# A change to a kernel

A Trainium2 kernel in Tile for eight cores. Each change is traced through the code before it is run; then its result is given, and at the end why.

## The inputs

From the reference program:

~~~python
kernel_name = 'mk_adj_resnorm_d2_adj_r2_3860de'
~~~

The reference program's inputs, by name, type and shape, before any split over the cores:

~~~text
x: bfloat16 [64, 128, 128]
adj: bfloat16 [128, 128]
L0_gnn_Wg0: bfloat16 [128, 128]
L0_gnn_bg0: bfloat16 [128]
L0_gnn_Wg1: bfloat16 [128, 128]
L0_gnn_bg1: bfloat16 [128]
L0_gnn_Wih: bfloat16 [4, 512, 128]
L0_gnn_Whh: bfloat16 [4, 512, 128]
L0_gnn_bih: bfloat16 [4, 512]
L0_gnn_bhh: bfloat16 [4, 512]
L1_gnn_W: bfloat16 [128, 384]
~~~

## The kernel

This version passes the check below.

~~~python
import numpy as np
from contextlib import ExitStack
import concourse.bass as bass
import concourse.tile as tile
from concourse import mybir
from concourse.libnrt import PhysicalAddress, get_dma_mask_from_physical, logical_to_physical_core_id
BF = mybir.dt.bfloat16
F32 = mybir.dt.float32
ACT = mybir.ActivationFunctionType
ALU = mybir.AluOpType
AX = mybir.AxisListType
NB = 8
GB = 2
NG = NB // GB
EPS = 1e-5
BIG = 1.0e30
STAG = 1.5
NAT = (1, 0, 3, 2)
def input_shard_spec():
    return {"x": (("core_a", "core_b", "hbm"), None, None)}
def _targets(arm):
    r = arm.logical % 8
    dst_phys = logical_to_physical_core_id(arm.logical - r, arm.node_id_4)
    return r, dst_phys
def kernel(tc, ins, outs):
    nc = tc.nc
    x, adj = ins["x"], ins["adj"]
    Wih, Whh = ins["L0_gnn_Wih"], ins["L0_gnn_Whh"]
    bih, bhh = ins["L0_gnn_bih"], ins["L0_gnn_bhh"]
    W = ins["L1_gnn_W"]
    out = outs[0]
    es = ExitStack()
    with es:
        cst = es.enter_context(tc.tile_pool(name="cst", bufs=1))
        wk = es.enter_context(tc.tile_pool(name="wk", bufs=3))
        psL = es.enter_context(tc.tile_pool(name="psL", bufs=1, space=bass.MemoryType.PSUM))
        psM = es.enter_context(tc.tile_pool(name="psM", bufs=4, space=bass.MemoryType.PSUM))
        def mps(name, dt=F32):
            return psM.tile([128, 512 if dt == F32 else 1024], dt, name=name, tag="misc")
        def gps(g, name):
            return psL.tile([128, 512], F32, name=name, tag=f"gate{g}")
        nc.scalar.preload_act_table(ACT.Sigmoid)
        adj_s = cst.tile([128, 128], BF, name="adj_s")
        xn = [cst.tile([128, GB, 128], BF, name=f"xn{g}") for g in range(NG)]
        wg = cst.tile([128, 2, 128], BF, name="wg")
        bgb = cst.tile([128, 2, 128], BF, name="bgb")
        biasT = cst.tile([128, 4, 128], BF, name="biasT")
        wihn = [cst.tile([128, 4, 128], BF, name=f"wihn{p}") for p in range(4)]
        whhn = [cst.tile([128, 4, 128], BF, name=f"whhn{p}") if p else None for p in range(4)]
        wn = cst.tile([128, 384], BF, name="wn")
        def ld_x(g, eng):
            eng.dma_start(xn[g][:], x[g * GB:(g + 1) * GB].rearrange("b t d -> t b d"))
        nc.vector.memset(biasT[:], 0.0)
        nc.sync.dma_start(adj_s[:], adj[:, :])
        nc.scalar.dma_start(wg[:, 0, :], ins["L0_gnn_Wg0"][:, :])
        ld_x(0, nc.sync)
        nc.scalar.dma_start(bgb[:, 0, :], ins["L0_gnn_bg0"][:].partition_broadcast(128))
        nc.sync.dma_start(wihn[0][:], Wih[0].rearrange("(q s) d -> q s d", s=4))
        nc.scalar.dma_start(wg[:, 1, :], ins["L0_gnn_Wg1"][:, :])
        ld_x(1, nc.sync)
        nc.scalar.dma_start(bgb[:, 1, :], ins["L0_gnn_bg1"][:].partition_broadcast(128))
        ld_x(2, nc.sync)
        nc.scalar.dma_start(biasT[0:4], bih[:, :].rearrange("p (g h) -> g p h", g=4))
        ld_x(3, nc.sync)
        nc.scalar.dma_start(biasT[4:8], bhh[:, :].rearrange("p (g h) -> g p h", g=4))
        for p in range(1, 4):
            nc.sync.dma_start(wihn[p][:], Wih[p].rearrange("(q s) d -> q s d", s=4))
            nc.sync.dma_start(whhn[p][:], Whh[p].rearrange("(q s) d -> q s d", s=4))
        nc.sync.dma_start(wn[:], W[:, :])
        ident = cst.tile([128, 128], BF, name="ident")
        nc.gpsimd.memset(ident[:], 0.0)
        nc.gpsimd.affine_select(out=ident[:], in_=ident[:], compare_op=ALU.not_equal, fill=1.0, base=0,
                                pattern=[[-1, 128]], channel_multiplier=1)
        sel = cst.tile([128, 4], BF, name="sel")
        for j in range(4):
            nc.vector.tensor_add(sel[:, j:j + 1], ident[:, NAT[j]:NAT[j] + 1], ident[:, NAT[j] + 4:NAT[j] + 5])
        hmask = cst.tile([128, 4], BF, name="hmask")
        nc.vector.tensor_reduce(hmask[:], ident[:].rearrange("p (h e) -> p h e", h=4), axis=AX.X, op=ALU.max)
        mh = cst.tile([128, 2], F32, name="mh")
        nc.vector.memset(mh[:], -0.5)
        vaug = [cst.tile([128, GB, 4, 33], BF, name=f"vaug{g}") for g in range(NG)]
        for g in range(NG):
            nc.gpsimd.memset(vaug[g][:, :, :, 32:33], 1.0)
        gath = [nc.dram_tensor(f"gath{g}", [7, GB, 128, 128], BF) for g in range(NG)]
        adjT = cst.tile([128, 128], BF, name="adjT")
        pt = mps("padj", BF)
        nc.tensor.transpose(pt[:, :128], adj_s[:], ident[:])
        nc.vector.tensor_copy(adjT[:], pt[:, :128])
        mb = cst.tile([128, 128], BF, name="mb")
        nc.vector.tensor_scalar(mb[:], adj_s[:], 0.0, BIG, op0=ALU.is_equal, op1=ALU.mult)
        wT = [cst.tile([128, 8, 128], BF, name=f"wT{p}") for p in range(4)]
        def prep_w(p):
            for half, src in enumerate((wihn[p], whhn[p]) if p else (wihn[p],)):
                pw = mps(f"pw{p}{half}", BF)
                for j in range(4):
                    nc.tensor.transpose(pw[:, j * 128:(j + 1) * 128], src[:, j, :], ident[:])
                cp = nc.scalar.copy if half == 0 else nc.vector.tensor_copy
                cp(wT[p][:, half * 4:half * 4 + 4, :].rearrange("k g (a s) -> k g a s", s=4),
                   pw[:, :512].rearrange("k (s g a) -> k g a s", s=4, g=4))
        hT = [cst.tile([128, GB, 128], BF, name=f"hT{g}") for g in range(NG)]
        GW = GB * 128
        def gcn(g):
            adjB = adjT[:].unsqueeze(1).broadcast_to([128, GB, 128])
            z = gps(g, f"z{g}")
            for b in range(GB):
                nc.tensor.matmul(z[:, b * 128:(b + 1) * 128], lhsT=xn[g][:, b, :], rhs=adjT[:], start=True, stop=True)
            zT = wk.tile([128, GW], BF, name="zT")
            nc.vector.tensor_copy(zT[:], z[:, :GW])
            h1 = mps(f"h1{g}")
            nc.tensor.matmul(h1[:, :GW], lhsT=wg[:, 0, :], rhs=zT[:], start=True, stop=False)
            nc.tensor.matmul(h1[:, :GW].rearrange("q (b t) -> q b t", b=GB), lhsT=bgb[:, 0, :], rhs=adjB, start=False, stop=True)
            h1T = wk.tile([128, GW], BF, name="h1T")
            nc.scalar.activation(h1T[:], h1[:, :GW], ACT.Relu)
            u2 = gps(g, f"u2{g}")
            for b in range(GB):
                nc.tensor.matmul(u2[:, b * 128:(b + 1) * 128], lhsT=h1T[:, b * 128:(b + 1) * 128], rhs=wg[:, 1, :], start=True, stop=True)
            u2n = wk.tile([128, GW], BF, name="u2n")
            nc.vector.tensor_copy(u2n[:], u2[:, :GW])
            h2 = mps(f"h2{g}")
            nc.tensor.matmul(h2[:, :GW].rearrange("q (b t) -> q b t", b=GB), lhsT=bgb[:, 1, :], rhs=adjB, start=True, stop=False, skip_group_check=True)
            for b in range(GB):
                nc.tensor.matmul(h2[:, b * 128:(b + 1) * 128], lhsT=u2n[:, b * 128:(b + 1) * 128], rhs=adjT[:], start=False, stop=True, skip_group_check=True)
            nc.scalar.activation(hT[g][:].rearrange("q b t -> q (b t)"), h2[:, :GW], ACT.Relu)
        last_act = [None]
        def lstm_level(g, p):
            nw = 128 // p
            N = GB * nw
            h = hT[g]
            def xs(t):
                return h[:, :, 0:nw * p].rearrange("q b (k p) -> q b k p", p=p)[:, :, :, t]
            def seg(ap):
                return ap.rearrange("q (b k) -> q b k", b=GB)
            hprev = None
            A = wk.tile([128, 5 * N], BF, name=f"A{g}", tag=f"A{g}", bufs=2)
            for t in range(p):
                first, lastt = t == 0, t == p - 1
                lo = 1 if first else 0
                ps = psL.tile([128, 512], F32, name=f"ps{g}_{p}_{t}", tag=f"gate{g}")
                if p == 1:
                    ps2 = mps(f"psg{g}")
                    spans = [(ps, [1, 2]), (ps2, [3])]
                else:
                    spans = [(ps, list(range(lo, 4)))]
                where = {}
                for tl, gates in spans:
                    n = len(gates)
                    nc.tensor.matmul(tl[:, :n * N].rearrange("q (a n) -> q a n", a=n), lhsT=biasT[:, p - 1, :],
                                     rhs=sel[:, gates[0]:gates[0] + n].unsqueeze(2).broadcast_to([128, n, N]),
                                     start=True, stop=False, skip_group_check=True)
                    for k, j in enumerate(gates):
                        dst = tl[:, k * N:(k + 1) * N]
                        where[j] = (tl, k)
                        nc.tensor.matmul(seg(dst), lhsT=wT[p - 1][:, NAT[j], :], rhs=xs(t), start=False, stop=first, skip_group_check=True)
                if not first:
                    for j in range(4):
                        tl, k = where[j]
                        nc.tensor.matmul(tl[:, k * N:(k + 1) * N], lhsT=wT[p - 1][:, 4 + NAT[j], :], rhs=hprev[:], start=False, stop=True, skip_group_check=True)
                tl, k = where[lo]
                nc.scalar.activation(A[:, lo * N:3 * N], tl[:, k * N:(k + 3 - lo) * N], ACT.Sigmoid)
                tl, k = where[3]
                nc.scalar.activation(A[:, 4 * N:], tl[:, k * N:(k + 1) * N], ACT.Tanh)
                if lastt:
                    ctile = wk.tile([128, N], BF, name=f"C{g}", tag=f"C{g}", bufs=2)
                    C = ctile[:]
                else:
                    An = wk.tile([128, 5 * N], BF, name=f"A{g}", tag=f"A{g}", bufs=2)
                    C = An[:, 3 * N:4 * N]
                if first:
                    nc.vector.tensor_mul(C, A[:, N:2 * N], A[:, 4 * N:])
                else:
                    P = wk.tile([128, 2 * N], BF, name=f"P{g}", tag=f"P{g}", bufs=2)
                    nc.vector.tensor_mul(P[:], A[:, 0:2 * N], A[:, 3 * N:])
                    nc.vector.tensor_add(C, P[:, :N], P[:, N:])
                T = wk.tile([128, N], BF, name=f"T{g}", tag=f"T{g}", bufs=2)
                last_act[0] = nc.scalar.activation(T[:], C, ACT.Tanh)
                if lastt:
                    nc.vector.tensor_mul(xs(p - 1), seg(A[:, 2 * N:3 * N]), seg(T[:]))
                else:
                    hprev = wk.tile([128, N], BF, name=f"H{g}", tag=f"H{g}", bufs=2)
                    nc.vector.tensor_mul(hprev[:], A[:, 2 * N:3 * N], T[:])
                    A = An
                yield
        def stats(src, g, nm):
            st = wk.tile([128, GB, 6], F32, name=f"st{nm}")
            mv = wk.tile([128, GB, 2], F32, name=f"mv{nm}")
            for b in range(GB):
                nc.vector.bn_stats(st[:, b, :], src(b))
                nc.vector.bn_aggr(mv[:, b, :], st[:, b, :])
            ve = wk.tile([128, GB], F32, name=f"ve{nm}")
            rs = wk.tile([128, GB], F32, name=f"rs{nm}")
            nc.gpsimd.tensor_scalar(ve[:], mv[:, :, 1], EPS, None, op0=ALU.add)
            nc.gpsimd.tensor_tensor(rs[:], ve[:], mh[:, :GB], op=ALU.pow)
            return mv, rs
        scale = 1.0 / float(np.sqrt(32.0))
        wqT = cst.tile([128, 2, 128], BF, name="wqT")
        wqz = cst.tile([128, 4, 128], BF, name="wqz")
        Mh = cst.tile([128, 4, 128], BF, name="Mh")
        def prep_qk():
            pq = mps("pq", BF)
            nc.tensor.transpose(pq[:, 0:128], wn[:, 0:128], ident[:])
            nc.tensor.transpose(pq[:, 128:256], wn[:, 128:256], ident[:])
            nc.vector.tensor_copy(wqT[:].rearrange("q a b -> q (a b)"), pq[:, :256])
            nc.vector.tensor_mul(wqz[:], wqT[:, 0, :].unsqueeze(1).broadcast_to([128, 4, 128]),
                                 hmask[:].unsqueeze(2).broadcast_to([128, 4, 128]))
            pm = mps("pm")
            for h in range(4):
                nc.tensor.matmul(pm[:, h * 128:(h + 1) * 128], lhsT=wqz[:, h, :], rhs=wqT[:, 1, :], start=True, stop=True)
            nc.vector.tensor_scalar(Mh[:].rearrange("q a b -> q (a b)"), pm[:], -scale, None, op0=ALU.mult)
        x1 = [cst.tile([128, GB, 128], BF, name=f"x1{g}") for g in range(NG)]
        x1T = [cst.tile([128, GB, 128], BF, name=f"x1T{g}") for g in range(NG)]
        Gt = [cst.tile([128, 4, GB, 128], BF, name=f"Gt{g}") for g in range(NG)]
        mn = [cst.tile([128, GB * 4], F32, name=f"mn{g}") for g in range(NG)]
        ot = [cst.tile([128, GB, 128], BF, name=f"ot{g}") for g in range(NG)]
        spt = {}
        def pre_attn(g):
            xh = gps(g, f"xh{g}")
            xv = xh[:, :GW].rearrange("q (b d) -> q b d", b=GB)
            nc.tensor.matmul(xv, lhsT=ident[:], rhs=xn[g][:], start=True, stop=False, skip_group_check=True)
            for b in range(GB):
                nc.tensor.matmul(xv[:, b, :], lhsT=hT[g][:, b, :], rhs=ident[:], start=False, stop=True, skip_group_check=True)
            mv, rs = stats(lambda b: xv[:, b, :], g, "a")
            yield
            for b in range(GB):
                nc.vector.tensor_scalar(x1[g][:, b, :], xv[:, b, :], mv[:, b, 0:1], rs[:, b:b + 1], op0=ALU.subtract, op1=ALU.mult)
            pt = mps(f"pt{g}", BF)
            for b in range(GB):
                nc.tensor.transpose(pt[:, b * 128:(b + 1) * 128], x1[g][:, b, :], ident[:])
            nc.vector.tensor_copy(x1T[g][:].rearrange("q a b -> q (a b)"), pt[:, :GW])
            yield
            for hh in range(2):
                gp = mps(f"gp{g}{hh}")
                for k in range(2):
                    nc.tensor.matmul(gp[:, k * GW:(k + 1) * GW], lhsT=Mh[:, hh * 2 + k, :], rhs=x1T[g][:].rearrange("q a b -> q (a b)"), start=True, stop=True)
                dst = Gt[g][:, hh * 2:hh * 2 + 2].rearrange("q a b c -> q (a b c)")
                if g == NG - 1 and hh == 1:
                    nc.scalar.copy(dst, gp[:])
                else:
                    nc.vector.tensor_copy(dst, gp[:])
            vp = gps(g, f"vp{g}")
            for b in range(GB):
                nc.tensor.matmul(vp[:, b * 128:(b + 1) * 128], lhsT=x1T[g][:, b, :], rhs=wn[:, 256:384], start=True, stop=True)
            nc.scalar.copy(vaug[g][:, :, :, 0:32], vp[:, :GW].rearrange("q (b h e) -> q b h e", b=GB, h=4))
            yield
        def attn(g):
            op = None
            for b in range(GB):
                sp = gps(g, f"sp{g}{b}")
                sv = sp[:].rearrange("q (h j) -> q h j", h=4)
                nc.tensor.matmul(sv, lhsT=ident[:], rhs=mb[:].unsqueeze(1).broadcast_to([128, 4, 128]),
                                 start=True, stop=False, skip_group_check=True)
                for h in range(4):
                    nc.tensor.matmul(sv[:, h, :], lhsT=Gt[g][:, h, b, :], rhs=x1T[g][:, b, :], start=False, stop=True, skip_group_check=True)
                nc.vector.tensor_reduce(mn[g][:, b * 4:(b + 1) * 4], sv, axis=AX.X, op=ALU.min)
                pn = wk.tile([128, 4, 128], BF, name="pn", bufs=4)
                for h in range(4):
                    e = nc.scalar.activation(pn[:, h, :], sv[:, h, :], ACT.Exp, scale=-1.0, bias=mn[g][:, b * 4 + h:b * 4 + h + 1])
                    tc.add_manual_dep(e.ins, last_act[0].ins.name, mybir.DependencyInfo(mybir.DependencyClass.NoSync, mybir.DependencyReason.DATA), reason="table")
                tp = mps(f"tp{g}{b}", BF)
                for h in range(4):
                    nc.tensor.transpose(tp[:, h * 128:(h + 1) * 128], pn[:, h, :], ident[:])
                pT = wk.tile([128, 512], BF, name="pT", bufs=4)
                nc.vector.tensor_copy(pT[:], tp[:, :512])
                if b == 0:
                    op = mps(f"op{g}")
                    ov = op[:, :GB * 132].rearrange("q (b h e) -> q b h e", b=GB, h=4)
                for h in range(4):
                    nc.tensor.matmul(ov[:, b, h, :], lhsT=pT[:, h * 128:(h + 1) * 128], rhs=vaug[g][:, b, h, :], start=True, stop=True, skip_group_check=True)
            rc = wk.tile([128, GB, 4], F32, name="rc")
            nc.vector.reciprocal(rc[:], ov[:, :, :, 32])
            y = wk.tile([128, GB, 128], BF, name="y")
            nc.vector.tensor_mul(y[:].rearrange("q b (h e) -> q b h e", h=4), ov[:, :, :, 0:32], rc[:].unsqueeze(3).broadcast_to([128, GB, 4, 32]))
            y2 = wk.tile([128, GB, 128], BF, name="y2")
            eng = nc.gpsimd if g < NG - 1 else nc.vector
            eng.tensor_add(y2[:], y[:], x1[g][:])
            mv, rs = stats(lambda b: y2[:, b, :], g, "b")
            for b in range(GB):
                eng.tensor_scalar(ot[g][:, b, :], y2[:, b, :], mv[:, b, 0:1], rs[:, b:b + 1], op0=ALU.subtract, op1=ALU.mult)
        gcn(0)
        prep_w(0)
        gcn(1)
        prep_w(1)
        gcn(2)
        gcn(3)
        prep_w(2)
        prep_w(3)
        def lstm(g):
            for p in range(1, 5):
                yield from lstm_level(g, p)
            yield from pre_attn(g)
            while True:
                yield
        gens = [lstm(g) for g in range(NG)]
        for k, g in sorted((k + STAG * g, g) for g in range(NG) for k in range(14)):
            next(gens[g])
            if k == 4 and g == 0:
                prep_qk()
        with tc.collective(replica_groups=[list(range(8))], shared_outs=[t[:, :, :, :] for t in gath], sems=NG) as cc:
            for g in range(NG):
                attn(g)
                orow = out[:, :, :].rearrange("(r b) t d -> t r b d", r=8)
                nc.sync.dma_start(orow[:, 0, g * GB:(g + 1) * GB, :], ot[g][:])
                for arm in tc.SwitchCoreId([mybir.EngineType.Pool, mybir.EngineType.SP]):
                    r, dst = _targets(arm)
                    pa = PhysicalAddress.from_phys(dst, node_id=arm.node_id_4)
                    mask = get_dma_mask_from_physical(arm.pa.phys, dst)
                    if r == 0:
                        if g == 0:
                            cc.wait_entry_barrier(synchronizes=[gath[0][:, :, :, :]])
                        inc = 0
                        for k in range(1, 8):
                            src = logical_to_physical_core_id(arm.logical + k, arm.node_id_4)
                            inc += bin(get_dma_mask_from_physical(src, dst)).count("1")
                        cc.wait_inc(cc.sems[g], inc, acquire=[gath[g][:, :, :, :]])
                        nc.sync.dma_start(out[:, :, :].rearrange("(r b) t d -> r b t d", r=8)[1:8, g * GB:(g + 1) * GB], gath[g][:, :, :, :])
                    else:
                        cc.remote_dma(gath[g][r - 1].rearrange("b t d -> t b d"), ot[g][:], remote_sem=cc.sems[g],
                                      pid=pa.pnc, routing_id=pa.rid, dma_engine_mask=mask)
~~~

## The check

Each version is built for the chip and then run in the instruction-level simulator with its race detector on. The run must end, and the outputs must be finite and agree with the reference within bounds. A version can fail by a data race, a semaphore race, a deadlock, NaN or inf, wrong values, a read of memory that it has not written, or a refusal by the build. The simulator fills memory that was never written with NaN and refuses most reads of bytes that still belong to an earlier tile. Tile gives a tile its slot at its first write; tiles of one tag take their slots in the order in which the code first writes them, while other ready work may be reordered; a deadlock over slots is found when the kernel is built. The race detector takes semaphore waits and drains, with what follows from them, as order. Queue order serves between TensorE's matmuls and transposes, except in the row-tile case below; on another engine it does not order a compute instruction's write after an earlier compute instruction's read, whatever the distance. It also counts as data races, when nothing orders them, two engines on one PSUM bank and 32-partition quadrant, reads included; two matmuls from different row tiles of one tiling mode into one bank and quadrant; and two Pool instructions in which different Q7 cores both read or both write the same 16 partitions, the cores being counted from each operand's start partition. A wait on an engine's compute instruction covers its earlier compute instructions. Most reads of SBUF or PSUM bytes last written under another tensor's name are refused, padding included.

## Change 1, to the kernel above

~~~diff
--- before.py
+++ after.py
@@ -6,6 +6,7 @@
 from concourse.libnrt import PhysicalAddress, get_dma_mask_from_physical, logical_to_physical_core_id
 BF = mybir.dt.bfloat16
 F32 = mybir.dt.float32
+F16 = mybir.dt.float16
 ACT = mybir.ActivationFunctionType
 ALU = mybir.AluOpType
 AX = mybir.AxisListType
@@ -39,7 +40,7 @@
             return psM.tile([128, 512 if dt == F32 else 1024], dt, name=name, tag="misc")
         def gps(g, name):
             return psL.tile([128, 512], F32, name=name, tag=f"gate{g}")
-        nc.scalar.preload_act_table(ACT.Sigmoid)
+        nc.scalar.preload_act_table(ACT.Exp)
         adj_s = cst.tile([128, 128], BF, name="adj_s")
         xn = [cst.tile([128, GB, 128], BF, name=f"xn{g}") for g in range(NG)]
         wg = cst.tile([128, 2, 128], BF, name="wg")
@@ -71,9 +72,15 @@
         nc.gpsimd.memset(ident[:], 0.0)
         nc.gpsimd.affine_select(out=ident[:], in_=ident[:], compare_op=ALU.not_equal, fill=1.0, base=0,
                                 pattern=[[-1, 128]], channel_multiplier=1)
+        nident = cst.tile([128, 128], BF, name="nident")
+        nc.gpsimd.tensor_scalar(nident[:], ident[:], -1.0, None, op0=ALU.mult)
+        gident = cst.tile([128, 128], BF, name="gident")
+        nc.vector.tensor_copy(gident[:], ident[:])
+        nc.vector.tensor_scalar(gident[:, 64:96], ident[:, 64:96], 2.0, None, op0=ALU.mult)
         sel = cst.tile([128, 4], BF, name="sel")
         for j in range(4):
             nc.vector.tensor_add(sel[:, j:j + 1], ident[:, NAT[j]:NAT[j] + 1], ident[:, NAT[j] + 4:NAT[j] + 5])
+        nc.vector.tensor_scalar(sel[:, 3:4], sel[:, 3:4], 2.0, None, op0=ALU.mult)
         hmask = cst.tile([128, 4], BF, name="hmask")
         nc.vector.tensor_reduce(hmask[:], ident[:].rearrange("p (h e) -> p h e", h=4), axis=AX.X, op=ALU.max)
         mh = cst.tile([128, 2], F32, name="mh")
@@ -91,9 +98,9 @@
         wT = [cst.tile([128, 8, 128], BF, name=f"wT{p}") for p in range(4)]
         def prep_w(p):
             for half, src in enumerate((wihn[p], whhn[p]) if p else (wihn[p],)):
-                pw = mps(f"pw{p}{half}", BF)
+                pw = mps(f"pw{p}{half}")
                 for j in range(4):
-                    nc.tensor.transpose(pw[:, j * 128:(j + 1) * 128], src[:, j, :], ident[:])
+                    nc.tensor.matmul(pw[:, j * 128:(j + 1) * 128], lhsT=src[:, j, :], rhs=gident[:], start=True, stop=True)
                 cp = nc.scalar.copy if half == 0 else nc.vector.tensor_copy
                 cp(wT[p][:, half * 4:half * 4 + 4, :].rearrange("k g (a s) -> k g a s", s=4),
                    pw[:, :512].rearrange("k (s g a) -> k g a s", s=4, g=4))
@@ -121,7 +128,6 @@
             for b in range(GB):
                 nc.tensor.matmul(h2[:, b * 128:(b + 1) * 128], lhsT=u2n[:, b * 128:(b + 1) * 128], rhs=adjT[:], start=False, stop=True, skip_group_check=True)
             nc.scalar.activation(hT[g][:].rearrange("q b t -> q (b t)"), h2[:, :GW], ACT.Relu)
-        last_act = [None]
         def lstm_level(g, p):
             nw = 128 // p
             N = GB * nw
@@ -131,7 +137,7 @@
             def seg(ap):
                 return ap.rearrange("q (b k) -> q b k", b=GB)
             hprev = None
-            A = wk.tile([128, 5 * N], BF, name=f"A{g}", tag=f"A{g}", bufs=2)
+            A = wk.tile([128, 5 * N], F16, name=f"A{g}", tag=f"A{g}", bufs=2)
             for t in range(p):
                 first, lastt = t == 0, t == p - 1
                 lo = 1 if first else 0
@@ -155,29 +161,31 @@
                     for j in range(4):
                         tl, k = where[j]
                         nc.tensor.matmul(tl[:, k * N:(k + 1) * N], lhsT=wT[p - 1][:, 4 + NAT[j], :], rhs=hprev[:], start=False, stop=True, skip_group_check=True)
-                tl, k = where[lo]
-                nc.scalar.activation(A[:, lo * N:3 * N], tl[:, k * N:(k + 3 - lo) * N], ACT.Sigmoid)
-                tl, k = where[3]
-                nc.scalar.activation(A[:, 4 * N:], tl[:, k * N:(k + 1) * N], ACT.Tanh)
+                for tl, gates in spans:
+                    n = len(gates)
+                    nc.scalar.activation(A[:, (1 + gates[0]) * N:(1 + gates[0] + n) * N], tl[:, :n * N], ACT.Tanh, scale=0.5)
+                sg = A[:, (1 + lo) * N:4 * N]
+                nc.vector.tensor_scalar(sg, sg, 0.5, 0.5, op0=ALU.mult, op1=ALU.add)
                 if lastt:
-                    ctile = wk.tile([128, N], BF, name=f"C{g}", tag=f"C{g}", bufs=2)
+                    ctile = wk.tile([128, N], F16, name=f"C{g}", tag=f"C{g}", bufs=2)
                     C = ctile[:]
                 else:
-                    An = wk.tile([128, 5 * N], BF, name=f"A{g}", tag=f"A{g}", bufs=2)
-                    C = An[:, 3 * N:4 * N]
+                    An = wk.tile([128, 5 * N], F16, name=f"A{g}", tag=f"A{g}", bufs=2)
+                    C = An[:, 0:N]
                 if first:
-                    nc.vector.tensor_mul(C, A[:, N:2 * N], A[:, 4 * N:])
-                else:
-                    P = wk.tile([128, 2 * N], BF, name=f"P{g}", tag=f"P{g}", bufs=2)
-                    nc.vector.tensor_mul(P[:], A[:, 0:2 * N], A[:, 3 * N:])
+                    nc.vector.tensor_mul(C, A[:, 2 * N:3 * N], A[:, 4 * N:])
+                else:
+                    P = wk.tile([128, 2 * N], F16, name=f"P{g}", tag=f"P{g}", bufs=2)
+                    nc.vector.tensor_mul(P[:].rearrange("q (a n) -> q a n", a=2), A[:, N:3 * N].rearrange("q (a n) -> q a n", a=2),
+                                         A[:].rearrange("q (a n) -> q a n", a=5)[:, 0:5:4, :])
                     nc.vector.tensor_add(C, P[:, :N], P[:, N:])
-                T = wk.tile([128, N], BF, name=f"T{g}", tag=f"T{g}", bufs=2)
-                last_act[0] = nc.scalar.activation(T[:], C, ACT.Tanh)
+                T = wk.tile([128, N], F16, name=f"T{g}", tag=f"T{g}", bufs=2)
+                nc.scalar.activation(T[:], C, ACT.Tanh)
                 if lastt:
-                    nc.vector.tensor_mul(xs(p - 1), seg(A[:, 2 * N:3 * N]), seg(T[:]))
+                    nc.vector.tensor_mul(xs(p - 1), seg(A[:, 3 * N:4 * N]), seg(T[:]))
                 else:
                     hprev = wk.tile([128, N], BF, name=f"H{g}", tag=f"H{g}", bufs=2)
-                    nc.vector.tensor_mul(hprev[:], A[:, 2 * N:3 * N], T[:])
+                    nc.vector.tensor_mul(hprev[:], A[:, 3 * N:4 * N], T[:])
                     A = An
                 yield
         def stats(src, g, nm):
@@ -186,10 +194,8 @@
             for b in range(GB):
                 nc.vector.bn_stats(st[:, b, :], src(b))
                 nc.vector.bn_aggr(mv[:, b, :], st[:, b, :])
-            ve = wk.tile([128, GB], F32, name=f"ve{nm}")
             rs = wk.tile([128, GB], F32, name=f"rs{nm}")
-            nc.gpsimd.tensor_scalar(ve[:], mv[:, :, 1], EPS, None, op0=ALU.add)
-            nc.gpsimd.tensor_tensor(rs[:], ve[:], mh[:, :GB], op=ALU.pow)
+            nc.gpsimd.tensor_scalar(rs[:], mv[:, :, 1], EPS, -0.5, op0=ALU.add, op1=ALU.pow)
             return mv, rs
         scale = 1.0 / float(np.sqrt(32.0))
         wqT = cst.tile([128, 2, 128], BF, name="wqT")
@@ -209,7 +215,7 @@
         x1 = [cst.tile([128, GB, 128], BF, name=f"x1{g}") for g in range(NG)]
         x1T = [cst.tile([128, GB, 128], BF, name=f"x1T{g}") for g in range(NG)]
         Gt = [cst.tile([128, 4, GB, 128], BF, name=f"Gt{g}") for g in range(NG)]
-        mn = [cst.tile([128, GB * 4], F32, name=f"mn{g}") for g in range(NG)]
+        mn = [cst.tile([128, GB * 4], BF, name=f"mn{g}") for g in range(NG)]
         ot = [cst.tile([128, GB, 128], BF, name=f"ot{g}") for g in range(NG)]
         spt = {}
         def pre_attn(g):
@@ -232,7 +238,7 @@
                 for k in range(2):
                     nc.tensor.matmul(gp[:, k * GW:(k + 1) * GW], lhsT=Mh[:, hh * 2 + k, :], rhs=x1T[g][:].rearrange("q a b -> q (a b)"), start=True, stop=True)
                 dst = Gt[g][:, hh * 2:hh * 2 + 2].rearrange("q a b c -> q (a b c)")
-                if g == NG - 1 and hh == 1:
+                if hh == 1:
                     nc.scalar.copy(dst, gp[:])
                 else:
                     nc.vector.tensor_copy(dst, gp[:])
@@ -244,22 +250,24 @@
         def attn(g):
             op = None
             for b in range(GB):
-                sp = gps(g, f"sp{g}{b}")
+                sp = gps(g, f"sp{g}{b}") if b == 0 else mps(f"sp{g}{b}")
                 sv = sp[:].rearrange("q (h j) -> q h j", h=4)
                 nc.tensor.matmul(sv, lhsT=ident[:], rhs=mb[:].unsqueeze(1).broadcast_to([128, 4, 128]),
                                  start=True, stop=False, skip_group_check=True)
                 for h in range(4):
                     nc.tensor.matmul(sv[:, h, :], lhsT=Gt[g][:, h, b, :], rhs=x1T[g][:, b, :], start=False, stop=True, skip_group_check=True)
                 nc.vector.tensor_reduce(mn[g][:, b * 4:(b + 1) * 4], sv, axis=AX.X, op=ALU.min)
+                nc.tensor.matmul(sv, lhsT=nident[:], rhs=mn[g][:, b * 4:(b + 1) * 4].unsqueeze(2).broadcast_to([128, 4, 128]), start=False, stop=True, skip_group_check=True)
                 pn = wk.tile([128, 4, 128], BF, name="pn", bufs=4)
-                for h in range(4):
-                    e = nc.scalar.activation(pn[:, h, :], sv[:, h, :], ACT.Exp, scale=-1.0, bias=mn[g][:, b * 4 + h:b * 4 + h + 1])
-                    tc.add_manual_dep(e.ins, last_act[0].ins.name, mybir.DependencyInfo(mybir.DependencyClass.NoSync, mybir.DependencyReason.DATA), reason="table")
+                nc.scalar.activation(pn[:], sv, ACT.Exp, scale=-1.0)
                 tp = mps(f"tp{g}{b}", BF)
                 for h in range(4):
                     nc.tensor.transpose(tp[:, h * 128:(h + 1) * 128], pn[:, h, :], ident[:])
                 pT = wk.tile([128, 512], BF, name="pT", bufs=4)
-                nc.vector.tensor_copy(pT[:], tp[:, :512])
+                if b == 0:
+                    nc.vector.tensor_copy(pT[:], tp[:, :512])
+                else:
+                    nc.scalar.copy(pT[:], tp[:, :512])
                 if b == 0:
                     op = mps(f"op{g}")
                     ov = op[:, :GB * 132].rearrange("q (b h e) -> q b h e", b=GB, h=4)
@@ -271,7 +279,7 @@
             nc.vector.tensor_mul(y[:].rearrange("q b (h e) -> q b h e", h=4), ov[:, :, :, 0:32], rc[:].unsqueeze(3).broadcast_to([128, GB, 4, 32]))
             y2 = wk.tile([128, GB, 128], BF, name="y2")
             eng = nc.gpsimd if g < NG - 1 else nc.vector
-            eng.tensor_add(y2[:], y[:], x1[g][:])
+            nc.vector.tensor_add(y2[:], y[:], x1[g][:])
             mv, rs = stats(lambda b: y2[:, b, :], g, "b")
             for b in range(GB):
                 eng.tensor_scalar(ot[g][:, b, :], y2[:, b, :], mv[:, b, 0:1], rs[:, b:b + 1], op0=ALU.subtract, op1=ALU.mult)
@@ -283,6 +291,25 @@
         gcn(3)
         prep_w(2)
         prep_w(3)
+        def send(g, cc):
+            orow = out[:, :, :].rearrange("(r b) t d -> t r b d", r=8)
+            nc.sync.dma_start(orow[:, 0, g * GB:(g + 1) * GB, :], ot[g][:])
+            for arm in tc.SwitchCoreId([mybir.EngineType.Pool, mybir.EngineType.SP]):
+                r, dst = _targets(arm)
+                pa = PhysicalAddress.from_phys(dst, node_id=arm.node_id_4)
+                mask = get_dma_mask_from_physical(arm.pa.phys, dst)
+                if r == 0:
+                    if g == 0:
+                        cc.wait_entry_barrier(synchronizes=[gath[0][:, :, :, :]])
+                    inc = 0
+                    for k in range(1, 8):
+                        src = logical_to_physical_core_id(arm.logical + k, arm.node_id_4)
+                        inc += bin(get_dma_mask_from_physical(src, dst)).count("1")
+                    cc.wait_inc(cc.sems[g], inc, acquire=[gath[g][:, :, :, :]])
+                    nc.sync.dma_start(out[:, :, :].rearrange("(r b) t d -> r b t d", r=8)[1:8, g * GB:(g + 1) * GB], gath[g][:, :, :, :])
+                else:
+                    cc.remote_dma(gath[g][r - 1].rearrange("b t d -> t b d"), ot[g][:], remote_sem=cc.sems[g],
+                                  pid=pa.pnc, routing_id=pa.rid, dma_engine_mask=mask)
         def lstm(g):
             for p in range(1, 5):
                 yield from lstm_level(g, p)
@@ -297,21 +324,4 @@
         with tc.collective(replica_groups=[list(range(8))], shared_outs=[t[:, :, :, :] for t in gath], sems=NG) as cc:
             for g in range(NG):
                 attn(g)
-                orow = out[:, :, :].rearrange("(r b) t d -> t r b d", r=8)
-                nc.sync.dma_start(orow[:, 0, g * GB:(g + 1) * GB, :], ot[g][:])
-                for arm in tc.SwitchCoreId([mybir.EngineType.Pool, mybir.EngineType.SP]):
-                    r, dst = _targets(arm)
-                    pa = PhysicalAddress.from_phys(dst, node_id=arm.node_id_4)
-                    mask = get_dma_mask_from_physical(arm.pa.phys, dst)
-                    if r == 0:
-                        if g == 0:
-                            cc.wait_entry_barrier(synchronizes=[gath[0][:, :, :, :]])
-                        inc = 0
-                        for k in range(1, 8):
-                            src = logical_to_physical_core_id(arm.logical + k, arm.node_id_4)
-                            inc += bin(get_dma_mask_from_physical(src, dst)).count("1")
-                        cc.wait_inc(cc.sems[g], inc, acquire=[gath[g][:, :, :, :]])
-                        nc.sync.dma_start(out[:, :, :].rearrange("(r b) t d -> r b t d", r=8)[1:8, g * GB:(g + 1) * GB], gath[g][:, :, :, :])
-                    else:
-                        cc.remote_dma(gath[g][r - 1].rearrange("b t d -> t b d"), ot[g][:], remote_sem=cc.sems[g],
-                                      pid=pa.pnc, routing_id=pa.rid, dma_engine_mask=mask)
+                send(g, cc)
~~~

### Trace

1. Hunks in order.
   - `F16` is added and the preload becomes `ACT.Exp`.
   - New const tiles are `nident` (Pool, -I) and `gident` (identity, columns 64:96 doubled). `sel[:, 3:4]` is doubled in place.
   - `prep_w`: `pw` becomes fp32 and the transposes become matmuls against `gident`.
   - `last_act` is removed.
   - `lstm_level`: A, C, P and T become fp16, the slot layout of A changes, and one Tanh at scale 0.5 plus a VectorE affine replaces Sigmoid.
   - `stats`: one Pool op replaces two.
   - `mn` becomes bf16. The `hh == 1` copy goes to ScalarE.
   - `attn`: `sp` for b=1 takes tag `misc`. A matmul with `nident` subtracts the minimum, one Exp replaces four, and the pT copy of b=1 moves to ScalarE. The manual dependency is removed.
   - The `y2` add goes to VectorE, and the sends move into `send`.

2. `gident`: does doubling columns 64:96 hit the tanh gate? The load `"(q s) d -> q s d", s=4` puts row 4q+s on partition q, so the natural gate is q//32 and q = 64..95 is gate 2. The matmul gives out[d, q'] = src[q', j, d]·gident[q', q'], a transpose with that gate doubled, exact in fp32 for bf16 inputs. `NAT[3]` is 2, so j=3 reads the doubled block, in both the Wih and the Whh halves. The bias takes `sel` column 3, which holds rows 2 and 6 and is also doubled. Scale 0.5 then restores tanh(x) for j=3 and gives x/2 for the others.

3. `pw` memory: fp32 [128, 512] is 2 KiB, one bank, and the bf16 tile of 1024 columns was also 2 KiB. Four `start=True` matmuls write disjoint columns. Each clears the bank's bits but not its data, per the Trainium skill's PSUM page, and nothing accumulates afterwards. `pw[:, :512]` is fully written before the copy reads it.

4. A's layout by hand. The writes are `A[:, (1 + gates[0]) * N:(1 + gates[0] + n) * N]`.
   - p=1, N=256: span [1,2] fills 512:1024 from `ps[:, :512]`; span [3] fills 1024:1280 from `ps2[:, :256]`.
   - p=2, t=0, N=128: gates [1,2,3] fill 256:640. At t=1, gates 0..3 fill 128:640 from `ps[:, :512]`.
   - p=4, t=3, N=64: 64:320 from 256 columns.

   So A is [C, f, i, o, g]. `sg` is (1+lo)N:4N, which covers f (when present), i and o, and 0.5·tanh(x/2)+0.5 is the sigmoid. Slot g is excluded, correctly.

5. Does any read touch an unwritten slot 0? At t=0 the product is `A[:, 2 * N:3 * N]` times `A[:, 4 * N:]`, i·g, with no read of 0:N. At t≥1, `[:, 0:5:4, :]` selects blocks 0 and 4, paired with f and i from N:3N. Block 0 was written under this same tile as `An[:, 0:N]` one step earlier. The output gate is now read at 3N:4N in both branches. Every byte has its own writer.

6. Slots of tag `A{g}`, two buffers. At step t the live pair is A and An. At t+1 the next An is first written after P and reuses the first A, whose last reader was the `hprev` product at step t. That product precedes the matmuls that feed step t+1. The next level's A is first written by ScalarE after the previous level's last tile is in use, and its slot's reader is likewise finished work. No cycle forms.

7. Can ScalarE's writes and the in-place `sg` collide? Tile tracks the RAW on A, and the later PSUM reuse waits for the activations. `hprev` stays bf16, so the matmul operands keep one dtype; C, P and T never enter TensorE.

8. `stats`: `op0=ALU.add, op1=ALU.pow` with immediates EPS and -0.5 gives (var+EPS)^-0.5 on SBUF. The input view `mv[:, :, 1]` was read by Pool before. Pow on Pool was already used in the tensor_tensor form; the Trainium skill does not say whether the scalar form differs. Start partitions are 0, so the cores do not mix. `mh` is left unread, harmlessly.

9. `nident`: Pool reads `ident` after `affine_select` on the same partitions, a dependency Tile sees. No PSUM is involved.

10. Does the subtraction matmul accumulate? The bank's opening matmul over `sv` has `start=True` and covers all 512 columns, setting their bits. The h matmuls add. The new matmul has `start=False`, so it adds -mn. It reads `mn`, which comes out of the reduce over `sv`, so the reduce is finished before it writes; Exp then waits for TensorE. Other rows of `mn` meet -0.0 and are finite (at most about 1e30), so no NaN arises. The rhs broadcast [128, 4, 128] is 512 columns, the bank limit.

11. Does bf16 rounding of the minimum hurt? Every pn of a row is scaled by the same factor, and the ones column of `vaug` sums the same pn, so `rc` cancels it. A minimum of -10 rounds by at most about 0.03, giving exp of a small positive number. A masked entry gives exp(-1e30) = 0. A fully masked row gives a difference of 0, because 1e30 in bf16 is exact in `mn`. As for the low-precision check, the op is min, not an add, and `hmask` has a bf16 max reduce of the same kind.

12. `misc` slots in `attn`: first writes run tp0, op, sp1, tp1, then the next group. `op` stays live across sp1 and tp1, so at most three are live per group. tp0 of the next group takes a slot freed by a pT copy, which needs only its own transposes. `op` of the next group finds a slot free, since its first matmul reads pT, whose copy has by then freed tp0 of that group. PSUM remains 4 + 4 banks, and no circular wait appears.

13. Removal of the table dependency: it was NoSync, so no data order goes with it. The Trainium skill's ScalarE page lists tanh and relu in exp's set, and the back end places loads anyway. The other engine moves are PSUM to SBUF on ScalarE and an SBUF add on VectorE, both legal. `send` keeps the barrier, `inc`, semaphore and mask lines unchanged, called after each `attn(g)`. SBUF grows by only 512 bytes for the two constants.

14. Weighing: no fault was found. The riskiest new access is the strided read of A, closed by `C = An[:, 0:N]`. What remains is builder acceptance of the stepped slice and of the Pool pow form. The forecast is a pass.

Verdict before the run: it passes the check (chance of passing: 85 in 100).

### Result

The version was refused by the build.

~~~text
AssertionError: tensor_scalar on nc.gpsimd: op0=add and op1=pow must each be one of bypass, add, subtract, mult, max, min, is_equal, is_gt, is_ge, is_le, is_lt, the Pool engine's TENSOR_SCALAR op set (neuron-cc: NCC_IXCG966 "Instruction engine check failed (Pool)"; a bit-vector op pair is a Vector-engine-only form there, NCC_IBIR766). not_equal and the bit-vector ops run on nc.vector.tensor_scalar; divide, pow, mod and abs_max on neither engine's tensor_scalar
~~~

## Trying a fix

The message names tensor_scalar on nc.gpsimd with op0=add and op1=pow. Only one line has that pair: in stats, `nc.gpsimd.tensor_scalar(rs[:], mv[:, :, 1], EPS, -0.5, op0=ALU.add, op1=ALU.pow)`. The change set it off by folding two Pool instructions into one. The add is in the listed Pool set and pow is not; the earlier code took its power with tensor_tensor, which the build had accepted. Step 8 carried that acceptance over to another instruction. The repair must supply (var + EPS)^-0.5 without pow in a tensor_scalar. Moving the line to VectorE would not do, since the message rules pow out there too. The add therefore writes `ve`, and tensor_tensor raises it to `mh`, which is still -0.5. The other Pool tensor_scalar calls use only mult or subtract with mult.

~~~diff
--- before.py
+++ after.py
@@ -196,5 +196,7 @@
                 nc.vector.bn_aggr(mv[:, b, :], st[:, b, :])
             rs = wk.tile([128, GB], F32, name=f"rs{nm}")
-            nc.gpsimd.tensor_scalar(rs[:], mv[:, :, 1], EPS, -0.5, op0=ALU.add, op1=ALU.pow)
+            ve = wk.tile([128, GB], F32, name=f"ve{nm}")
+            nc.gpsimd.tensor_scalar(ve[:], mv[:, :, 1], EPS, None, op0=ALU.add)
+            nc.gpsimd.tensor_tensor(rs[:], ve[:], mh[:, :GB], op=ALU.pow)
             return mv, rs
         scale = 1.0 / float(np.sqrt(32.0))
~~~

Both Pool instructions are forms that the passing kernel already used, on partitions 0 to 127, so the refusal should go. The `ve` tiles cost three small buffers for each of two tags, as before the change. The refusal stopped the build early, so the stepped slice of A, the bf16 minimum and the added misc tile per group are still untested. Their shapes, slots and values recount cleanly, which makes a pass likely. Chance of passing: 84 in 100.

The patched version passed the check.

The run confirms that the refusal is gone and that the rest of change 1 passes the check, the stepped read of A and the bf16 minimum included; the patched version was not run on a chip. The patch cures the fault. It gives up only the merging of the two Pool instructions in `stats` and adds no order beyond the dependencies of `ve` and `mh`. The printed code shows no other place to mend.

## Why change 1 failed

What decides the case is the message's own rule: `op0` and `op1` of a Pool `tensor_scalar` are each tested against that instruction's op set, whatever another Pool instruction accepts. Before the change, `stats` kept to it: its Pool `tensor_scalar` only added EPS, and the power was a `tensor_tensor` whose exponent came from the tile `mh`.

On a chip. The build refuses this version, so no program exists and nothing reaches a chip.

The trace in hindsight. Step 8 went wrong. It reached the right line, wrote that "Pow on Pool was already used in the tensor_tensor form", and left open whether the scalar form differs. Its flat statement that the pair `op0=ALU.add, op1=ALU.pow` gives (var+EPS)^-0.5 is false for this instruction, because the build does not accept `pow` there. Legality in one instruction form was carried over to another. The printed code gave a hint: the earlier kernel kept a constant tile, filled by `nc.vector.memset(mh[:], -0.5)`, so that `pow` could be a `tensor_tensor`. Step 8 noticed that `mh` was left unread and called it harmless.

Step 14 named the Pool `pow` form as a remaining doubt, yet ranked the strided read of A as the riskiest new access and forecast a pass at 85 in 100. The patched version keeps that strided read and passes. The deciding step for that read, step 5, holds: `C = An[:, 0:N]` writes the block that the next step reads. Step 11 has a small slip that does not bear on the refusal: rounding can move the minimum either way, so the largest exponent of a row may also be slightly negative. The common factor cancels in either case.

To carry over. When a change writes or alters a `tensor_scalar` on Pool, for instance by folding a two-tensor operation into it, check each of `op0` and `op1` against the op set of that instruction on that engine; `pow` accepted in Pool's `tensor_tensor` does not make it legal in `tensor_scalar`.
